# A change to a kernel

A Trainium2 kernel in Tile. Each change is traced through the code before it is run; then its result is given, and at the end why.

## The inputs

The reference program's inputs, by name, type and shape:

~~~text
x: float32 [64, 128, 512]
fside_16xSxS_0: float32 [16, 128, 128]
cond_64: float32 [64, 64]
mask_BxS_bk0: bool [64, 128]
mask_BxS_bf1: bool [64, 128]
L0_cond_g_in: float32 [512]
L0_cond_null_attn_bias: float32 [16]
L0_cond_Wq: float32 [512, 1024]
L0_cond_Wkv: float32 [512, 128]
L0_cond_Wo: float32 [1024, 512]
L0_cond_g_out: float32 [512]
L1_cond_g_norm: float32 [512]
L1_cond_Wq: float32 [512, 1024]
L1_cond_Wkv: float32 [512, 128]
L1_cond_q_scale: float32 [64]
L1_cond_k_scale: float32 [64]
L1_cond_null_attn_bias: float32 [16]
L1_cond_w0: float32 [1, 512]
L1_cond_b0: float32 [512]
L1_cond_g0: float32 [512]
L1_cond_w1: float32 [512, 512]
L1_cond_b1: float32 [512]
L1_cond_g1: float32 [512]
L1_cond_w2: float32 [512, 16]
L1_cond_b2: float32 [16]
L1_cond_Wout: float32 [1024, 512]
L1_cond_g_out: float32 [512]
~~~

## The kernel

This version passes the check below. Parts that the changes do not touch are left out, as marked.

~~~python
from contextlib import ExitStack
import concourse.bass as bass
import concourse.tile as tile
from concourse import mybir
from concourse.masks import make_identity
from concourse._compat import with_exitstack
F32 = mybir.dt.float32
F32R = mybir.dt.float32r
I32 = mybir.dt.int32
U8 = mybir.dt.uint8
AF = mybir.ActivationFunctionType
ALU = mybir.AluOpType
AX = mybir.AxisListType
PSUM = bass.MemoryType.PSUM
P = 128
S = 128
DIM = 512
H = 16
DH = 64
NC = DIM // P
NP = H // 2
NQ = H * DH
WC = 18 * DH
BANKS = (
# ... lines 25 to 27 left out
KEYC = (16 * DH, 0)
VALC = (17 * DH, DH)
QHEADS = (((14, 16),), ((0, 4), (4, 8), (8, 12), (12, 16)))
QCOLS = (((0, 16, 0),), ((0, 16, 2 * DH),))
HQ = S // 2
KC = 3 * HQ
KN = KC + 2
NT = 4
SQ = 32
NS = S // SQ
SCALED = (1, 3)
MB = 2
EPS = 1e-5
NEG = -1e38
BIG = 3e38
NORM2_MIN = 1e-24
ENGINES = {
# ... lines 45 to 50 left out
def tile_two_attention_layers(ctx: ExitStack, tc: tile.TileContext, a, out: bass.AP):
    nc = tc.nc
    x = a["x"]
    B = x.shape[0]
    def pool(name, bufs, **kw):
        return ctx.enter_context(tc.tile_pool(name=name, bufs=bufs, **kw))
    const = pool("const", 1)
    def cons(shape, name, dt=F32):
        return const.tile(shape, dt, tag=name, name=name)
    wts = pool("wts", 1)
    stg = pool("stg", 1)
    p1 = pool("p1", 1)
    p2 = pool("p2", 2)
    p4 = pool("p4", 4)
    ps = pool("s", 5)
    ps_sim = pool("ps_sim", 2, space=PSUM)
    ps_tr = pool("ps_tr", 3, space=PSUM)
# ... lines 68 to 70 left out
    mid = pdr.tile([B, S, DIM], F32, tag="mid", name="mid")
    bias1 = pdr.tile([P, 4, 2, KN], F32, tag="bias1", name="bias1")
    ident = cons([P, P], "ident")
    neghalf = cons([P, 7], "neghalf")
    NB = 2
# ... lines 76 to 82 left out
    nvrow = cons([P, DH], "nvrow")
# ... lines 84 to 91 left out
    def pow_neghalf(t, n):
        nc.gpsimd.tensor_tensor(t, t, neghalf[:, 0:n], ALU.pow)
    def ln_stats(src, root=True):
        st = p4.tile([P, 6], F32, tag="st", name="st")
        nc.vector.bn_stats(st, src)
        mv = p4.tile([P, 2], F32, tag="mv", name="mv")
        nc.vector.bn_aggr(mv, st)
        rs = p4.tile([P, 1], F32, tag="rs", name="rs")
        if root:
            ln_root((mv, rs))
        return mv, rs
    def ln_root(stats):
        mv, rs = stats[0:2]
        nc.gpsimd.tensor_scalar_add(rs, mv[:, 1:2], EPS)
        pow_neghalf(rs, 1)
    def split_lo(lo, src, hi):
        nc.vector.tensor_tensor(lo, src, hi.bitcast(F32), ALU.subtract)
    def in_both(t, row):
        for m in range(2):
            nc.sync.dma_start(out=t[m * DH : (m + 1) * DH, :], in_=row[:, None])
    def null_bias(L):
        t = p1.tile([P, 4, 2], F32, tag=f"nbias{L}", name="nbias")
        rows = a[names[L][5]].rearrange("(g m t) -> m g t", m=2, t=2)
        for m in range(2):
            with nc.allow_non_contiguous_dma(reason="8 biases, once"):
                nc.sync.dma_start(
                    out=t[m * HQ : (m + 1) * HQ], in_=rows[m].partition_broadcast(HQ)
                )
        return t
    def null_halves(L, col):
        hi, lo = nulls[L]
        nc.vector.tensor_copy(hi, col)
        split_lo(lo, col, hi)
    def prep_layer(L, w, raws):
        g_in, Wq, Wkv = (a[n] for n in names[L][0:3])
        def first():
            w["gin"] = p1.tile([P, NC], F32, tag=f"gin{L}", name="gin")
            with nc.allow_non_contiguous_dma(reason="512 gains, once"):
                nc.sync.dma_start(out=w["gin"], in_=g_in.rearrange("(c p) -> p c", p=P))
            w["wh"] = wts.tile([P, NC, WC], F32R, tag=f"wh{L}", name="wh")
            w["wl"] = wts.tile([P, NC, WC], F32R, tag=f"wl{L}", name="wl")
        def load(c):
            cs = slice(c * P, (c + 1) * P)
            raw = w["raw", c] = raws(c)
            for h0, nh, n0 in QCOLS[L]:
                nc.sync.dma_start(
                    out=raw[:, n0 : n0 + nh * DH], in_=Wq[cs, h0 * DH : (h0 + nh) * DH]
                )
            nk_ = 1 if VALC[L] == KEYC[L] + DH else 2
            for n0, k0 in ((KEYC[L], 0), (VALC[L], DH))[0:nk_]:
                width = 2 * DH // nk_
                nc.sync.dma_start(out=raw[:, n0 : n0 + width], in_=Wkv[cs, k0 : k0 + width])
        def high(c, n0=0, n1=WC):
            nc.scalar.activation(
                w["wh"][:, c, n0:n1], w["raw", c][:, n0:n1], AF.Copy,
                scale=w["gin"][:, c : c + 1],
            )
        def low(c, n0=0, n1=WC):
            nc.vector.scalar_tensor_tensor(
                w["wl"][:, c, n0:n1], w["raw", c][:, n0:n1], w["gin"][:, c : c + 1],
                w["wh"][:, c, n0:n1].bitcast(F32), ALU.mult, ALU.subtract,
            )
        return first, load, high, low
    def prep_out(L, w, raws, held):
        Wo = a[names[L][3]].rearrange("(c p) m -> p c m", p=P)
        tags = ("woh", "wol") if L == 0 else ("wh0", "wl0")
        def first():
            for k, part in enumerate(("woh", "wol")):
                w[part] = wts.tile([P, NP, DIM], F32R, tag=tags[k], name=part)
        def load(m):
            w["rawo", m] = raws(m)
            nc.sync.dma_start(out=w["rawo", m], in_=Wo[:, held * m : held * m + held, :])
        def part(hp):
            return w["rawo", hp // held][:, hp % held, :]
        def high(hp):
            if "woh" not in w:
                first()
            nc.scalar.copy(w["woh"][:, hp, :], part(hp))
        def low(hp):
            split_lo(w["wol"][:, hp, :], part(hp), w["woh"][:, hp, :])
        def gain():
            w["gout"] = p1.tile([P, DIM], F32, tag="gout", name="gout")
            nc.sync.dma_start(out=w["gout"], in_=a[names[L][4]].partition_broadcast(P))
# ... lines 175 to 177 left out
    def by_column(t):
        return t.rearrange("p (c k b) -> p c b k", b=2, k=SQ)
    def columns(t):
        return t.rearrange("p (c b k) -> p c b k", b=2, k=SQ)
    def causal():
        both = p1.tile([P, KC + S], F32, tag="yn", name="causal")
# ... lines 184 to 189 left out
        for m in range(2):
            half = slice(m * HQ, (m + 1) * HQ)
            nc.sync.dma_start(out=both[half, 0:HQ], in_=rows[0:HQ, 0:HQ])
            nc.sync.dma_start(out=both[half, HQ:KC], in_=rows[HQ:S, :])
        return both[:, 0:KC]
    def load_bias0(g):
        raw = p1.tile([P, 2, KC], F32, tag=f"o{'hl'[g % 2]}{g // 2}", name="rawb")
        for m in range(2):
            heads = a["fside_16xSxS_0"][4 * g + 2 * m : 4 * g + 2 * m + 2]
            half = slice(m * HQ, (m + 1) * HQ)
            for q, c0, c1 in ((0, 0, HQ), (HQ, HQ, KC)):
                nc.sync.dma_start(
                    out=raw[half, :, c0:c1],
                    in_=heads[:, q : q + HQ, 0 : c1 - c0].rearrange("t q k -> q t k"),
                )
        return raw
    def place_null(out, nb):
        nc.scalar.copy(out[:, :, 0 :: KN - 1], nb[:, :, None].to_broadcast([P, 2, 2]))
    def bias0(raw, hidden, nb, out):
        nc.gpsimd.tensor_tensor(
            raw, raw, hidden[:, None, :].to_broadcast([P, 2, KC]), ALU.add
        )
        for t in range(2):
            nc.scalar.copy(columns(out[:, t, 1 : KC + 1]), by_column(raw[:, t, :]))
        place_null(out, nb)
    def prep_bias1():
        d = {}
        def rows():
            big = wts.tile([P, 7, DIM], F32, tag="wh1", name="rows")
            for n, name in enumerate(("w0", "b0", "g0", "b1", "g1")):
                src = a[f"L1_cond_{name}"]
                if len(src.shape) == 2:
# ... lines 222 to 224 left out
            d["w1"] = wts.tile([P, NC, DIM], F32, tag="wl1", name="w1")
# ... lines 226 to 244 left out
        def null_norm():
            nn = d["nn"] = cons([P, 1], "nn")
            nc.vector.scalar_tensor_tensor(ks2, ks2, 8.0, d["ksc"], ALU.mult, ALU.mult)
            sq = p2.tile([P, DH], F32, tag="sq", name="sq")
            nc.vector.tensor_tensor(sq, nk, nk, ALU.mult)
            nc.vector.tensor_reduce(nn, sq, AX.X, ALU.add)
        def null_root():
            nc.gpsimd.tensor_scalar_max(d["nn"], d["nn"], NORM2_MIN)
            pow_neghalf(d["nn"], 1)
        def null_key():
            col = d["nn"]
            nc.vector.scalar_tensor_tensor(
                col, col, d["q_scale"], d["k_scale"], ALU.mult, ALU.mult
            )
            nc.vector.scalar_tensor_tensor(col, col, 8.0, nkcol, ALU.mult, ALU.mult)
            null_halves(1, col)
        def position():
            posi = d["posi"] = p4.tile([P, 1], I32, tag="posi", name="posi")
            nc.gpsimd.iota(posi, [[0, 1]], base=0, channel_multiplier=1)
        def first():
            d["h"] = p1.tile([P, 2, DIM], F32, tag="work", name="h0")
            h = d["h"][:, 0, :]
            pos = p4.tile([P, 1], F32, tag="pos", name="pos")
            nc.vector.tensor_copy(pos, d["posi"])
            nc.vector.scalar_tensor_tensor(h, d["w0"], pos, d["b0"], ALU.mult, ALU.add)
            d["stats"] = ln_stats(h, root=False)
        def second():
            ps = d["ps"] = ps_tr.tile([P, DIM], F32, tag="tr", name="ps_h1")
            for c in range(NC):
                nc.tensor.matmul(
                    ps, d["hT", 0][:, c, :], d["w1"][:, c, :],
                    start=(c == 0), stop=(c == NC - 1),
                )
        def third():
            d["h"] = p1.tile([P, 2, DIM], F32, tag="work", name="h1")
            h = d["h"][:, 0, :]
            nc.vector.tensor_tensor(h, d["ps"], d["b1"], ALU.add)
            d["stats"] = ln_stats(h, root=False)
        def root():
            ln_root(d["stats"])
        def half(n):
            mv, rs = d["stats"]
            h = d["h"][:, 0, :]
            nc.vector.scalar_tensor_tensor(
                h, h, mv[:, 0:1], d[f"g{n}"], ALU.subtract, ALU.mult
            )
            nc.vector.tensor_scalar(h, h, rs, 0.5, ALU.mult, ALU.mult)
        def tanh():
            nc.scalar.activation(d["h"][:, 1, :], d["h"][:, 0, :], AF.Tanh)
        def silu():
            h, th = (d["h"][:, k, :] for k in range(2))
            nc.vector.scalar_tensor_tensor(h, th, 1.0, h, ALU.add, ALU.mult)
        def turn():
            ps = d["ps"] = ps_tr.tile([P, NC, P], F32, tag="tr", name="ps_hT")
            for c in range(NC):
                nc.tensor.transpose(ps[:, c, :], d["h"][:, 0, c * P : (c + 1) * P], ident)
        def turned(n):
            nc.vector.tensor_copy(d["hT", n], d["ps"])
        def table():
            pst = d["ps"] = ps_tr.tile([H, P], F32, tag="tr", name="ps_table")
            for c in range(NC):
                nc.tensor.matmul(
                    pst, d["w2"][:, c, :], d["hT", 1][:, c, :],
                    start=(c == 0), stop=(c == NC - 1),
                )
        def rows_of_table():
            work = p1.tile([P, 2, DIM], F32, tag="work", name="table")
# ... lines 312 to 314 left out
            scratch = pdr.tile([2, 8, 2 * P], F32, tag="scratch", name="scratch")
# ... lines 316 to 318 left out
            d["raw"] = wts.tile([P, 4, 2, KC], F32, tag="wh1", name="raw_bias")
            for m in range(2):
                half = d["raw"][m * HQ : (m + 1) * HQ].rearrange("p g t c -> p (g t) c")
                for c0, n in ((0, S), (S, HQ)):
                    nc.sync.dma_start(
                        out=half[:, :, c0 : c0 + n],
                        in_=bass.AP(
                            scratch.tensor, scratch.offset + m * 8 * 2 * P + HQ,
                            [[1, HQ], [2 * P, 8], [1, n]],
                        ),
                    )
            d["bias"] = wts.tile([P, 4, 2, KN], F32, tag="wl1", name="bias1")
        def in_order(g):
            for t in range(2):
                nc.scalar.copy(
                    columns(d["bias"][:, g, t, 1 : KC + 1]), by_column(d["raw"][:, g, t, ::-1])
                )
            place_null(d["bias"][:, g], d["nb"][:, g])
            nc.sync.dma_start(out=bias1[:, g], in_=d["bias"][:, g])
        steps = [("", rows), ("", null_norm), ("", null_root), ("", null_key)]
        for n in range(2):
            steps += (
                [("", position), ("DVE", first)] if n == 0
                else [("products", second), ("sums", third)]
            )
            steps += [
                ("", root), ("DVE", half, n), ("ACT", tanh), ("DVE", silu), ("turn", turn),
                ("turned", turned, n),
            ]
        steps += [("products", table), ("sums", rows_of_table)]
        return steps + [("ACT", in_order, m) for m in range(4)]
    mu8s, masked = {}, set()
    def mask_rows(L, b):
        g = b // MB
        if (L, g) not in mu8s:
            mu8 = mu8s[L, g] = p2.tile([P, MB, KC], U8, tag="mu8", name="mu8")
            rows = masks[L][g * MB : (g + 1) * MB]
            nc.sync.dma_start(out=mu8[:, :, HQ:KC], in_=rows.partition_broadcast(P))
            nc.sync.dma_start(out=mu8[:, :, 0:HQ], in_=rows[:, 0:HQ].partition_broadcast(P))
    def mask_row(L, b):
        g = b // MB
        madd = madds[g % 2]
        if (L, g) not in masked:
            masked.add((L, g))
            for k in range(MB):
                nc.gpsimd.tensor_scalar(
                    columns(madd[:, k, 1 : KC + 1]), by_column(mu8s[L, g][:, k]), -NEG, NEG,
                    ALU.mult, ALU.add,
                )
        return madd[:, b % MB, :]
    class Duo:
        def __init__(self, d):
            self.d = d
            self.done = set()
            self.x, self.ps, self.q = {}, {}, {}
        def input(self, part, i):
            if part not in self.x:
                self.x[part] = p1.tile([P, NC, 2, P], F32R, tag=part, name=part)
            return self.x[part][:, :, i, :]
        def direct(self, n, k, chunks=None):
            w = ws[0]
            xh, xl = (self.x[part] for part in ("xh", "xl"))
            passes = ((w["wh"], xh), (w["wl"], xh), (w["wh"], xl))
            steps = chunks or [(4 * k + i) for i in range(4)]
            for i in steps:
                hp, i = divmod(i, 3 * NC)
                c, m = divmod(i, 3)
                if hp == 0 and i == 0:
                    pool_, tag = (
                        (ps_q, "q") if self.d else ((ps_sim, "sim"), (ps_sim, "sim"), (ps_tr, "tr"), (ps_y, "y"))[n]
                    )
                    self.ps[n] = pool_.tile([P, 2 - n // 3, 2, P], F32, tag=tag, name="pqT")
                lhs, rhs = passes[m]
                e = (2 * n + hp) * P
                nc.tensor.matmul(
                    self.ps[n][:, hp, :, :], lhs[:, c, e : e + P], rhs[:, c, :, :],
                    start=(i == 0 and (hp == 0 or chunks is None)),
                    stop=(i == 3 * NC - 1 and (hp == 1 - n // 3 or chunks is None)),
                )
        def queries(self, n):
            if n not in self.q:
                self.q[n] = [
                    p1.tile([P, 2, 2, 2, HQ], F32R, tag=f"qT{part}{n}", name="qT")
                    for part in "hl"
                ]
            return self.q[n]
        def parts(self, n):
            for t in self.queries(n):
                yield t.rearrange("p b f m r -> p m (b f) r")[:, 0 : 2 - n // 3]
            yield self.ps[n].rearrange("p m b (f r) -> p m (b f) r", r=HQ)
        def direct_high(self, n):
            hi, _, src = self.parts(n)
            nc.scalar.copy(hi, src)
        def direct_low(self, n):
            hi, lo, src = self.parts(n)
            split_lo(lo, src, hi)
    class Batch:
        def __init__(self, L, b, t):
            self.L, self.b, self.t = L, b, t
            self.w = ws[L]
            self.src = (x if L == 0 else mid)[b]
            self.done = set()
            self.duo = duos[b // 2] if L == 0 else None
            self.ps, self.rn = {}, {}
            self.q, self.pt_q, self.rows = {}, {}, {}
            self.sim, self.s, self.tt, self.turned = {}, {}, {}, {}
            self.pT, self.av, self.oh, self.ol = {}, {}, {}, {}
        def load(self, tag=None):
            self.x = p2.tile([P, DIM], F32, tag=tag or "x", name="x")
            nc.sync.dma_start(out=self.x, in_=self.src)
            if not tag:
                self.load_mask()
        def load_mask(self):
            mask_rows(self.L, self.b)
        def reload(self):
            self.xr = p2.tile([P, DIM], F32, tag="xr", name="xr")
            nc.sync.dma_start(out=self.xr, in_=self.src)
        def stats(self):
            self.st_x = ln_stats(self.x, root=False)
        def root(self):
            ln_root(self.st_x)
            mv, rs = self.st_x
            self.shift = p4.tile([P, 1], F32, tag="shift", name="shift")
            nc.gpsimd.tensor_scalar(self.shift, mv[:, 0:1], rs, -1.0, ALU.mult, ALU.mult)
        def norm(self):
            xn = p2.tile([P, DIM], F32, tag="xn", name="xn")
            o, i = xn, self.x
            if self.t > 3:
                o = o.rearrange("p (c b k) -> p c b k", c=NC, b=NS)
                i = i.rearrange("p (c k b) -> p c b k", c=NC, b=NS)
            nc.scalar.activation(o, i, AF.Identity, bias=self.shift, scale=self.st_x[1])
            self.x = xn
        def turn_x(self):
            if self.t < 4:
                pt = ps_tr.tile([P, NC, P], F32, tag="tr", name="pt_x")
                for c in range(NC):
                    nc.tensor.transpose(pt[:, c, :], self.x[:, c * P : (c + 1) * P], ident)
                self.xT = pt.rearrange("p c (i q) -> p i c q", q=SQ)
                return
            tt = self.tt["x"] = p2.tile([P, NS, NC, SQ], F32, tag="tt", name="tt")
            nc.vector.transpose(
                tt.rearrange("p b c i -> p c b i"),
                self.x.rearrange("p (c b k) -> p c b k", c=NC, b=NS),
            )
        def send_x(self):
            if self.t > 3:
                self.turned["x"] = pdr.tile(
                    [NS, P, NC * SQ], F32, tag=f"turnedx{self.t % 2}", name="turned"
                )
                nc.sync.dma_start(
                    out=self.turned["x"].rearrange("i (k b) n -> (i k) b n", b=NS),
                    in_=self.tt["x"].rearrange("p b c i -> p b (c i)"),
                )
        def fetch_x(self):
            if self.t > 3:
                self.xT = p1.tile([P, NS, NC, SQ], F32, tag="xT", name="xT")
                nc.sync.dma_start(
                    out=self.xT.rearrange("p i c q -> p i (c q)"),
                    in_=self.turned["x"].rearrange("i p n -> p i n"),
                )
        def input(self, part):
            if self.duo:
                return self.duo.input(part, self.b % 2)
            return p1.tile([P, NC, P], F32R, tag=part, name=part)
        def norm_high(self):
            self.xh = self.input("xh")
            nc.scalar.copy(self.by_square(self.xh), self.xT)
        def norm_low(self):
            self.xl = self.input("xl")
            engine = nc.vector if self.t < 4 else nc.gpsimd
            engine.tensor_tensor(
                self.by_square(self.xl), self.xT, self.by_square(self.xh).bitcast(F32),
                ALU.subtract,
            )
        def project(self, n, k, steps=None, columns=None):
# ... lines 494 to 498 left out
            for i in steps or range(e * k, e * k + e):
                if n not in self.ps:
                    self.ps[n] = ps_q.tile([P, nn], F32, tag="q", name="pq")
                lhs, rhs = passes[i % 3]
                c = i // 3
                nc.tensor.matmul(
                    self.ps[n][:, c0:c1], lhs[:, c, :], rhs[:, c, n0 + c0 : n0 + c1],
                    start=(i == 0), stop=(i == 3 * NC - 1),
                )
        def first_query(self, n):
            h0, h1 = QHEADS[self.L][n]
            return BANKS[self.L][n][1] - (h1 - h0) * DH if self.L else 0
        def take(self, n):
# ... lines 512 to 514 left out
            if self.L == 0:
                self.rows[n] = p1.tile([P, (h1 - h0) * DH], F32, tag="q0", name="q")
# ... lines 517 to 519 left out
            if n == 0:
                cols = [KEYC[1]] + cols
                self.rn = p4.tile([P, H + 1], F32, tag="rn", name="rn")
            rn = self.norms(n)
            for k, c in enumerate(cols):
                sq = p2.tile([P, DH], F32, tag="sq", name="sq")
# ... lines 526 to 528 left out
        def norms(self, n):
            h0, h1 = QHEADS[1][n]
            return self.rn[:, h0 + (n > 0) : h1 + 1]
        def power(self, n):
            rn = self.norms(n)
            nc.gpsimd.tensor_scalar_max(rn, rn, NORM2_MIN)
            pow_neghalf(rn, rn.shape[1])
        def part(self, columns, n, width):
            e = columns[self.L] - BANKS[self.L][n][0]
            return self.ps[n][:, e : e + width]
        def value(self):
            self.v = p4.tile([P, DH], F32, tag="v", name="v")
            nc.vector.tensor_tensor(self.v, self.part(VALC, 0, DH), nvrow, ALU.subtract)
        def early_value(self):
            self.ve = p4.tile([P, DH], F32, tag="ve", name="ve")
            nc.sync.dma_start(out=self.ve[HQ:S], in_=self.v[0:HQ])
        def key(self):
            self.mx, self.den = (
                p4.tile([P, 4, 2, 2], F32, tag=name, name=name) for name in ("mx", "den")
            )
            self.rd = p4.tile([P, 4, 2, 3], F32, tag="rd", name="rd")
            self.kd = p1.tile([P, 2, DH], F32, tag="kd", name="kd")
            k2 = self.part(KEYC, 0, DH)[:, None, :].to_broadcast([P, 2, DH])
            if self.L == 0:
                nc.vector.tensor_scalar_mul(self.kd, k2, DH**-0.5)
            else:
                nc.vector.scalar_tensor_tensor(
                    self.kd, k2, self.rn[:, 0:1],
                    ks2[:, None, :].to_broadcast([P, 2, DH]), ALU.mult, ALU.mult,
                )
        def scale(self, n):
            h0, h1 = QHEADS[1][n]
            nh = h1 - h0
            e = self.first_query(n)
            rn = self.rn[:, 1 + h0 : 1 + h1]
            self.rows[n] = p1.tile([P, nh * DH], F32, tag=("q0", "q1")[n % 2], name="q")
            nc.vector.tensor_tensor(
                self.rows[n].rearrange("p (h d) -> p h d", d=DH),
                self.ps[n][:, e:].rearrange("p (h d) -> p h d", d=DH),
                rn[:, :, None].to_broadcast([P, nh, DH]),
                ALU.mult,
            )
        def key_T(self):
            self.pk = ps_tr.tile([P, P], F32, tag="tr", name="pt_k")
            nc.tensor.transpose(self.pk, self.kd.rearrange("p t d -> p (t d)"), ident)
        def key_parts(self, t):
            half = slice(t * DH, (t + 1) * DH)
            for k in (self.kh, self.kl):
                yield columns(k[half, t, 1 : S + 1])
            yield by_column(self.pk[half, :])
        def null_part(self, t, k):
            if self.b < NB:
                half = slice(t * DH, (t + 1) * DH)
                to = (self.kh, self.kl)[k][half, t, 0 :: S + 1]
                (nc.vector.tensor_copy if k else nc.scalar.copy)(
                    to, nulls[self.L][k][half].to_broadcast([DH, 2])
                )
        def key_high(self):
            self.kh, self.kl = kbh[self.t % NB], kbl[self.t % NB]
            for t in range(2):
                hi, _, src = self.key_parts(t)
                nc.scalar.copy(hi, src)
                self.null_part(t, 0)
        def key_low(self):
            for t in range(2):
                hi, lo, src = self.key_parts(t)
                split_lo(lo, src, hi)
                self.null_part(t, 1)
        def query_T(self, n):
            m = (QHEADS[self.L][n][1] - QHEADS[self.L][n][0]) // 2
            pt = self.pt_q[n] = ps_tr.tile([P, m, P], F32, tag="tr", name="pt_q")
            for k in range(m):
                nc.tensor.transpose(pt[:, k, :], self.rows[n][:, k * P : (k + 1) * P], ident)
        def query_parts(self, n):
            if self.L == 0:
                for t in self.duo.queries(3):
                    yield t[:, self.b % 2, :, 1, :]
                yield self.pt_q[n].rearrange("p m (f r) -> p (m f) r", r=HQ)
                return
            if n not in self.q:
                part = "hl"[self.t % 2]
                self.q[n] = p1.tile([P, 2, 2, 2, HQ], F32R, tag=f"qT{part}{n}", name="qT")
            for k in range(2):
                yield self.q[n][:, k].rearrange("p f m r -> p m f r")
            yield self.pt_q[n].rearrange("p m (f r) -> p m f r", r=HQ)
        def query_high(self, n):
            hi, _, src = self.query_parts(n)
            nc.scalar.copy(hi, src)
        def query_low(self, n):
            hi, lo, src = self.query_parts(n)
            split_lo(lo, src, hi)
        def mask(self):
            self.mrow = mask_row(self.L, self.b)
        def bias_mask(self, g):
            s = self.s[g] = ps.tile([P, 2, KN], F32, tag="s", name="s")
            nc.gpsimd.tensor_tensor(
                s, self.w["bias", g], self.mrow[:, None, :].to_broadcast([P, 2, KN]), ALU.add,
            )
        def query(self, g, f):
            for k in range(2):
                t = self.duo.q[g][k][:, self.b % 2, f] if self.L == 0 else self.q[g][:, k, f]
                yield t.rearrange("p m r -> p (m r)")
        def logits(self, g):
            sim = self.sim[g] = ps_sim.tile([P, 2 * (KN + 2)], F32, tag="sim", name="sim")
            for f in range(2):
                qh, ql = self.query(g, f)
                kh, kl = (k[:, :, 0 : HQ * (f + 1) + 2] for k in (self.kh, self.kl))
                o = self.of_half(sim, f)
                nc.tensor.matmul(o, qh, kh, start=True, stop=False)
                nc.tensor.matmul(o, qh, kl, start=False, stop=False)
                nc.tensor.matmul(o, ql, kh, start=False, stop=True)
        def of_half(self, sim, f):
            o = sim[:, 0 : 2 * (HQ + 2)] if f == 0 else sim[:, 2 * (HQ + 2) :]
            return o.rearrange("p (t k) -> p t k", t=2)
        def keys(self, f):
            return slice((HQ + 1) * f, HQ + 1 + f * (S + 1))
        def peak(self, g):
            for f in range(2):
                for t in range(2):
                    s = self.s[g][:, t, self.keys(f)]
                    nc.vector.tensor_tensor_reduce(
                        s, self.of_half(self.sim[g], f)[:, t, f : (HQ + 1) * (f + 1)], s, -1.0,
                        BIG, ALU.add, ALU.min, self.mx[:, g, t, f : f + 1],
                    )
        def exps(self, g):
            for f in range(2):
                for t in range(2):
                    s = self.s[g][:, t, self.keys(f)]
                    nc.scalar.activation(
                        s, s, AF.Exp, bias=self.mx[:, g, t, f : f + 1], scale=-1.0,
                        accum_out=self.den[:, g, t, f : f + 1],
                    )
        def recip(self, g):
            den, rd = self.den[:, g], self.rd[:, g]
            nc.vector.reciprocal(rd[:, :, 0:1], den[:, :, 0:1])
            nc.vector.reciprocal(rd[:, :, 1:3], den[:, :, 1:2].to_broadcast([P, 2, 2]))
        def by_scale(self, g):
            return self.L == 1 and g in SCALED
        def weigh_scaled(self, g):
            if self.by_scale(g):
                for f in range(2):
                    for t in range(2):
                        s = self.s[g][:, t, 1 + f * HQ : 1 + HQ + f * S]
                        nc.scalar.activation(s, s, AF.Copy, scale=self.rd[:, g, t, f : f + 1])
        def weigh(self, g):
            if not self.by_scale(g):
                s = self.s[g][:, :, 1 : KC + 1].rearrange("p t (c k) -> p t c k", k=HQ)
                nc.gpsimd.tensor_tensor(
                    s, s, self.rd[:, g, :, :, None].to_broadcast([P, 2, 3, HQ]), ALU.mult
                )
        def turn(self, g):
            h, e = divmod(g, 2)
            if h not in self.tt:
                self.tt[h] = p2.tile([P, 6, 2, 2, SQ], F32, tag="tt", name="tt")
            nc.vector.transpose(
                self.tt[h][:, :, e].rearrange("p b t i -> p t b i"),
                self.s[g][:, :, 1 : KC + 1].rearrange("p t (b k) -> p t b k", k=SQ),
            )
        def send(self, h):
            self.turned[h] = pdr.tile(
                [3, P, 2, 4 * SQ], F32, tag=f"turned{h}{self.t % 2}", name="turned"
            )
            nc.sync.dma_start(
                out=self.turned[h].rearrange("c p b n -> p c (b n)"),
                in_=self.tt[h].rearrange("p (c b) g t i -> p c (b g t i)", b=2),
            )
        def fetch(self, h):
            if not self.pT:
                self.pT["early"] = p1.tile([P, 4, 4 * SQ], F32, tag="pTe", name="pTe")
            self.pT[h] = p1.tile([P, 4, 4 * SQ], F32, tag=f"pT{h}", name="pT")
            early = self.pT["early"][h * HQ : (h + 1) * HQ]
            for c, to in ((0, early), (1, self.pT[h][0:HQ]), (2, self.pT[h][HQ:S])):
                nc.sync.dma_start(
                    out=to,
                    in_=self.turned[h][c].rearrange("(i k) b n -> (k b) i n", i=NS),
                )
        def product(self, h, f, v, w):
            for t in range(2):
                nc.tensor.matmul(
                    self.av[h][t * DH : (t + 1) * DH, :, f, :], v,
                    w.rearrange("p (m i) (g t q) -> p t g m i q", m=2, t=2, q=SQ)[:, t]
                    .rearrange("p g m i q -> p g (m i) q"),
                    start=True, stop=True,
                )
        def values(self, h):
            self.av[h] = ps_tr.tile([P, 4, 2, HQ], F32, tag="tr", name="av")
            self.product(h, 1, self.v, self.pT[h])
        def values_early(self):
            for h, v in enumerate((self.v, self.ve)):
                half = slice(h * HQ, (h + 1) * HQ)
                self.product(h, 0, v[half], self.pT["early"][half])
        def by_square(self, o):
            return o.rearrange("p c (i q) -> p i c q", q=SQ)
        def values_high(self, h):
            self.oh[h] = p1.tile([P, 4, 2, HQ], F32R, tag=f"oh{h}", name="oh")
            nc.scalar.activation(self.oh[h], self.av[h], AF.Identity, bias=nvcol)
        def values_low(self, h):
            self.ol[h] = p1.tile([P, 4, 2, HQ], F32R, tag=f"ol{h}", name="ol")
            nc.vector.scalar_tensor_tensor(
                self.ol[h], self.av[h], nvcol, self.oh[h].bitcast(F32), ALU.add, ALU.subtract
            )
        def output(self, c):
            w = self.w
            if c == 0:
                self.y = ps_y.tile([P, DIM], F32, tag="y", name="y")
            oh, ol = (
                o[c // 4][:, c % 4].rearrange("p f r -> p (f r)") for o in (self.oh, self.ol)
            )
            for k, (lhs, rhs) in enumerate(((oh, w["woh"]), (oh, w["wol"]), (ol, w["woh"]))):
                nc.tensor.matmul(
                    self.y, lhs, rhs[:, c, :],
                    start=(c == 0 and k == 0), stop=(c == NP - 1 and k == 2),
                )
        def out_stats(self):
            self.st = ln_stats(self.y, root=False)
        def out_root(self):
            ln_root(self.st)
        def out_norm(self):
            self.yn = p1.tile([P, DIM], F32, tag="yn", name="yn")
            nc.vector.scalar_tensor_tensor(
                self.yn, self.y, self.st[0][:, 0:1], self.w["gout"], ALU.subtract, ALU.mult
            )
        def residual(self):
            nc.vector.scalar_tensor_tensor(
                self.xr, self.yn, self.st[1], self.xr, ALU.mult, ALU.add
            )
        def store(self):
            nc.sync.dma_start(out=(mid if self.L == 0 else out)[self.b], in_=self.xr)
# ... lines 757 to 759 left out
    def do(item, step):
        if step not in item.done:
            item.done.add(step)
            name, *args = step
            getattr(item, name)(*args)
    def begin():
        w = ws[0]
        raw = wts.tile([P, NC, WC], F32, tag="wh1", name="raw")
        rawo = wts.tile([P, NP, DIM], F32, tag="wl1", name="rawo")
        first, load, high, low = prep_layer(0, w, lambda c: raw[:, c, :])
        outs = prep_out(0, w, lambda m: rawo[:, 4 * m : 4 * m + 4, :], 4)
        duo, pair, more = duos[0], items[0][0:2], items[0][2:4]
        def do_all(which, *steps):
            for step in steps:
                for b in which:
                    do(b, (step,))
        def load_x(which, tag):
            for b in which:
                b.load(tag)
                b.done.add(("load",))
        load_x(pair, "x")
        load(0)
        first()
        nc.sync.dma_start(out=nk, in_=a["cond_64"][0].partition_broadcast(P))
        load(1)
# ... lines 785 to 791 left out
        nb = null_bias(0)
        nc.sync.dma_start(out=nvrow, in_=a["cond_64"][1].partition_broadcast(P))
        hidden = causal()
        rawb = [load_bias0(g) for g in range(4)]
        outs["first"]()
        for m in range(2):
            outs["load"](m)
        nc.gpsimd.memset(neghalf, -0.5)
        sq = p2.tile([P, DH], F32, tag="sq", name="sq")
# ... lines 801 to 813 left out
        def direct(n, *steps):
            duo.direct(n, None, [
                3 * NC * hp + 3 * c + m for hp in range(2 - n // 3) for c, m in steps
            ])
        half = NC // 2
        for m in ((0,), (1, 2)):
            for c in range(half):
                for n in range(NT):
                    direct(n, *((c, k) for k in m))
        do_all(more, "stats", "root", "norm")
        for n in range(NT):
            direct(n, *((c, m) for c in range(half, NC) for m in range(3)))
            for k in range(6 - 3 * (n // 3)):
                duo.done.add(("direct", n, k))
# ... lines 828 to 846 left out
        for g in range(4):
            w["bias", g] = wts.tile([P, 2, KN], F32, tag=f"bias{g}", name="bias0")
            bias0(rawb[g], hidden, nb[:, g], w["bias", g])
        return outs
    STEPS = (
        (
# ... lines 853 to 884 left out
            (3.86796, 0, ("weigh", 1)), (3.87293, 0, ("turn", 1)), (3.87790, 0, ("send", 0)),
            (3.88287, 0, ("fetch", 0)), (3.88785, 0, ("bias_mask", 2)),
            (3.89282, 0, ("logits", 2)), (3.89779, 0, ("peak", 2)), (3.90276, 0, ("exps", 2)),
            (3.90773, 0, ("recip", 2)), (3.91271, 0, ("weigh", 2)), (3.91768, 0, ("turn", 2)),
            (3.92265, 0, ("bias_mask", 3)), (3.92762, 0, ("logits", 3)),
            (3.93260, 0, ("peak", 3)), (3.93757, 0, ("exps", 3)), (3.94254, 0, ("recip", 3)),
            (3.94751, 0, ("weigh", 3)), (3.95249, 0, ("turn", 3)), (3.95746, 0, ("send", 1)),
            (3.96243, 0, ("fetch", 1)), (3.96740, 0, ("values", 0)),
            (3.97238, 0, ("values", 1)), (3.97735, 0, ("values_early",)),
            (3.98232, 0, ("values_high", 0)), (3.98729, 0, ("values_low", 0)),
            (3.99227, 0, ("values_high", 1)), (3.99724, 0, ("values_low", 1)),
            (4.00221, 0, ("output", 0)), (4.00718, 0, ("output", 1)),
            (4.01215, 0, ("output", 2)), (4.01713, 0, ("output", 3)),
            (4.02210, 0, ("output", 4)), (4.02707, 0, ("output", 5)),
            (4.03204, 0, ("output", 6)), (4.03702, 0, ("output", 7)),
# ... lines 900 to 912 left out
            (4.19613, 1, ("weigh", 1)), (4.20110, 1, ("turn", 1)), (4.20608, 1, ("send", 0)),
            (4.21105, 1, ("fetch", 0)), (4.21602, 1, ("bias_mask", 2)),
            (4.22099, 1, ("logits", 2)), (4.22597, 1, ("peak", 2)), (4.23094, 1, ("exps", 2)),
            (4.23591, 1, ("recip", 2)), (4.24088, 1, ("weigh", 2)), (4.24586, 1, ("turn", 2)),
            (4.25083, 1, ("bias_mask", 3)), (4.25580, 1, ("logits", 3)),
            (4.26077, 1, ("peak", 3)), (4.26575, 1, ("exps", 3)), (4.27072, 1, ("recip", 3)),
            (4.27569, 1, ("weigh", 3)), (4.28066, 1, ("turn", 3)), (4.28564, 1, ("send", 1)),
            (4.29061, 1, ("fetch", 1)), (4.29558, 1, ("values", 0)),
            (4.30055, 1, ("values", 1)), (4.30552, 1, ("values_early",)),
            (4.31050, 1, ("values_high", 0)), (4.31547, 1, ("values_low", 0)),
            (4.32044, 1, ("values_high", 1)), (4.32541, 1, ("values_low", 1)),
            (4.33039, 1, ("output", 0)), (4.33536, 1, ("output", 1)),
            (4.34033, 1, ("output", 2)), (4.34530, 1, ("output", 3)),
            (4.35028, 1, ("output", 4)), (4.35525, 1, ("output", 5)),
            (4.36022, 1, ("output", 6)), (4.36519, 1, ("output", 7)),
# ... lines 928 to 931 left out
        (
# ... lines 933 to 956 left out
            (7.74818, ("weigh", 1)), (7.75636, ("turn", 1)), (7.76455, ("send", 0)),
            (7.77273, ("fetch", 0)), (7.78091, ("bias_mask", 2)), (7.78909, ("logits", 2)),
            (7.79727, ("peak", 2)), (7.80545, ("exps", 2)), (7.81364, ("recip", 2)),
            (7.82182, ("weigh_scaled", 2)), (7.83000, ("weigh", 2)), (7.83818, ("turn", 2)),
            (7.84636, ("bias_mask", 3)), (7.85455, ("logits", 3)), (7.86273, ("peak", 3)),
            (7.87091, ("exps", 3)), (7.87909, ("recip", 3)), (7.88727, ("weigh_scaled", 3)),
            (7.89545, ("weigh", 3)), (7.90364, ("turn", 3)), (7.91182, ("send", 1)),
            (7.92000, ("fetch", 1)), (7.92818, ("values", 0)), (7.93636, ("values", 1)),
            (7.94455, ("values_early",)), (7.95273, ("values_high", 0)),
            (7.96091, ("values_low", 0)), (7.96909, ("values_high", 1)),
            (7.97727, ("values_low", 1)), (7.98545, ("output", 0)), (7.99364, ("output", 1)),
            (8.00182, ("output", 2)), (8.01000, ("output", 3)), (8.01818, ("output", 4)),
            (8.02636, ("output", 5)), (8.03455, ("output", 6)), (8.04273, ("output", 7)),
            (8.05091, ("out_stats",)), (8.05909, ("out_norm",)), (8.06727, ("out_root",)),
            (8.07545, ("reload",)), (8.08364, ("residual",)), (8.09182, ("store",)),
        ),
    )
    OUT_STEPS = (
# ... lines 975 to 988 left out
    SPAN = (32.5, 17.0)
    START = (0, B // 2 * SPAN[0] + 106.105)
    ROOM = 0.0
    plan = []
    def at(L, time, f, *args):
        plan.append((START[L] + time, f, *args))
    for d, duo in enumerate(duos):
        for time, i, step in STEPS[0]:
            at(0, (d + time) * SPAN[0], do, duo if i < 0 else items[0][2 * d + i], step)
    for b, item in enumerate(items[1]):
        for time, step in STEPS[1]:
            at(1, (b + time) * SPAN[1], do, item, step)
    with tc.manual_schedule(engines=ENGINES):
# ... lines 1002 to 1004 left out
        def with_room(time, steps):
            for kind, f, *args in steps:
                if kind in ("turn", "products"):
                    time += (ROOM - time) % SPAN[0]
                else:
                    time += 0.01 if kind in ("turned", "sums") else 5
                at(0, time, f, *args)
            return time
        time = with_room(5 * SPAN[0], prep_bias1())
        first, load, high, low = prep_layer(
            1, ws[1], lambda c: stg.tile([P, WC], F32, tag="stage", name="raw")
        )
        steps = [("", first)]
        for c in range(NC):
            steps += [
# ... lines 1020 to 1023 left out
        def rawo(m):
            held, tag = (p1, "work") if m % 2 else (stg, "stage")
            return held.tile([P, 2, DIM], F32, tag=tag, name="rawo")
        outs1 = prep_out(1, ws[1], rawo, 2)
        for m in range(2):
            at(0, time, outs1["load"], m)
        def bias(g):
            ws[1]["bias", g] = wts.tile([P, 2, KN], F32, tag=f"bias{g}", name="bias")
            nc.sync.dma_start(out=ws[1]["bias", g], in_=bias1[:, g])
# ... lines 1033 to 1037 left out
_INS = [
# ... lines 1039 to 1045 left out
def kernel(**inputs):
# ... lines 1047 to 1053 left out
    for name in _INS:
        arr = _np.ascontiguousarray(inputs[name])
        arrays[f"in_{name}_dram"] = arr
        args[name] = nc.dram_tensor(
            f"in_{name}_dram", arr.shape, _mybir.dt.from_np(arr.dtype), kind="ExternalInput"
        ).ap()
    out = nc.dram_tensor(
# ... lines 1061 to 1067 left out
~~~

## The check

Each version is built for the chip and then run in the instruction-level simulator with its race detector on. The run must end, and the outputs must be finite and agree with the reference within bounds. A version can fail by a data race, a semaphore race, a deadlock, NaN or inf, wrong values, a read of memory that it has not written, or a refusal by the build. The simulator fills memory that was never written with NaN and refuses most reads of bytes that still belong to an earlier tile. Tile gives a tile its slot at its first write; tiles of one tag take their slots in the order in which the code first writes them, while other ready work may be reordered; a deadlock over slots is found when the kernel is built.

## Change 1, to the kernel above

~~~diff
--- before.py
+++ after.py
@@ -422,7 +422,7 @@
             self.ps, self.rn = {}, {}
             self.q, self.pt_q, self.rows = {}, {}, {}
             self.sim, self.s, self.tt, self.turned = {}, {}, {}, {}
-            self.pT, self.av, self.oh, self.ol = {}, {}, {}, {}
+            self.oh, self.ol = {}, {}
         def load(self, tag=None):
             self.x = p2.tile([P, DIM], F32, tag=tag or "x", name="x")
             nc.sync.dma_start(out=self.x, in_=self.src)
@@ -537,11 +537,16 @@
             e = columns[self.L] - BANKS[self.L][n][0]
             return self.ps[n][:, e : e + width]
         def value(self):
-            self.v = p4.tile([P, DH], F32, tag="v", name="v")
-            nc.vector.tensor_tensor(self.v, self.part(VALC, 0, DH), nvrow, ALU.subtract)
+            self.v = p4.tile([P, 2, DH], F32, tag="v", name="v")
+            for f in range(2):
+                half = slice(f * HQ, (f + 1) * HQ)
+                nc.vector.tensor_tensor(
+                    self.v[half, f], self.part(VALC, 0, DH)[half], nvrow[half], ALU.subtract
+                )
         def early_value(self):
-            self.ve = p4.tile([P, DH], F32, tag="ve", name="ve")
-            nc.sync.dma_start(out=self.ve[HQ:S], in_=self.v[0:HQ])
+            for f in range(2):
+                here, there = (slice(k * HQ, (k + 1) * HQ) for k in (f, 1 - f))
+                nc.sync.dma_start(out=self.v[there, f], in_=self.v[here, f])
         def key(self):
             self.mx, self.den = (
                 p4.tile([P, 4, 2, 2], F32, tag=name, name=name) for name in ("mx", "den")
@@ -693,30 +698,24 @@
                 in_=self.tt[h].rearrange("p (c b) g t i -> p c (b g t i)", b=2),
             )
         def fetch(self, h):
-            if not self.pT:
-                self.pT["early"] = p1.tile([P, 4, 4 * SQ], F32, tag="pTe", name="pTe")
-            self.pT[h] = p1.tile([P, 4, 4 * SQ], F32, tag=f"pT{h}", name="pT")
-            early = self.pT["early"][h * HQ : (h + 1) * HQ]
-            for c, to in ((0, early), (1, self.pT[h][0:HQ]), (2, self.pT[h][HQ:S])):
-                nc.sync.dma_start(
-                    out=to,
-                    in_=self.turned[h][c].rearrange("(i k) b n -> (k b) i n", i=NS),
-                )
-        def product(self, h, f, v, w):
-            for t in range(2):
-                nc.tensor.matmul(
-                    self.av[h][t * DH : (t + 1) * DH, :, f, :], v,
-                    w.rearrange("p (m i) (g t q) -> p t g m i q", m=2, t=2, q=SQ)[:, t]
-                    .rearrange("p g m i q -> p g (m i) q"),
-                    start=True, stop=True,
-                )
-        def values(self, h):
-            self.av[h] = ps_tr.tile([P, 4, 2, HQ], F32, tag="tr", name="av")
-            self.product(h, 1, self.v, self.pT[h])
-        def values_early(self):
-            for h, v in enumerate((self.v, self.ve)):
-                half = slice(h * HQ, (h + 1) * HQ)
-                self.product(h, 0, v[half], self.pT["early"][half])
+            if h == 0:
+                self.pT = p1.tile([P, 3, 4, 4 * SQ], F32, tag="pT", name="pT")
+            nc.sync.dma_start(
+                out=self.pT[h * HQ : (h + 1) * HQ].rearrange("p c i n -> p (c i) n"),
+                in_=self.turned[h].rearrange("c (i k) b n -> (k b) (c i) n", i=NS),
+            )
+        def values(self):
+            self.av = [ps_tr.tile([P, 4, 2, HQ], F32, tag="tr", name="av") for h in range(2)]
+            for c in (1, 2, 0):
+                for h in range(2):
+                    half = slice(h * HQ, (h + 1) * HQ)
+                    w = self.pT[half, c].rearrange("p (m i) (g t q) -> p t g m i q", m=2, t=2, q=SQ)
+                    for t in range(2):
+                        nc.tensor.matmul(
+                            self.av[h][t * DH : (t + 1) * DH, :, c > 0, :], self.v[half, c > 1],
+                            w[:, t].rearrange("p g m i q -> p g (m i) q"),
+                            start=c < 2, stop=c != 1,
+                        )
         def by_square(self, o):
             return o.rearrange("p c (i q) -> p i c q", q=SQ)
         def values_high(self, h):
@@ -889,8 +888,7 @@
             (3.92265, 0, ("bias_mask", 3)), (3.92762, 0, ("logits", 3)),
             (3.93260, 0, ("peak", 3)), (3.93757, 0, ("exps", 3)), (3.94254, 0, ("recip", 3)),
             (3.94751, 0, ("weigh", 3)), (3.95249, 0, ("turn", 3)), (3.95746, 0, ("send", 1)),
-            (3.96243, 0, ("fetch", 1)), (3.96740, 0, ("values", 0)),
-            (3.97238, 0, ("values", 1)), (3.97735, 0, ("values_early",)),
+            (3.96243, 0, ("fetch", 1)), (3.97238, 0, ("values",)),
             (3.98232, 0, ("values_high", 0)), (3.98729, 0, ("values_low", 0)),
             (3.99227, 0, ("values_high", 1)), (3.99724, 0, ("values_low", 1)),
             (4.00221, 0, ("output", 0)), (4.00718, 0, ("output", 1)),
@@ -917,8 +915,7 @@
             (4.25083, 1, ("bias_mask", 3)), (4.25580, 1, ("logits", 3)),
             (4.26077, 1, ("peak", 3)), (4.26575, 1, ("exps", 3)), (4.27072, 1, ("recip", 3)),
             (4.27569, 1, ("weigh", 3)), (4.28066, 1, ("turn", 3)), (4.28564, 1, ("send", 1)),
-            (4.29061, 1, ("fetch", 1)), (4.29558, 1, ("values", 0)),
-            (4.30055, 1, ("values", 1)), (4.30552, 1, ("values_early",)),
+            (4.29061, 1, ("fetch", 1)), (4.30055, 1, ("values",)),
             (4.31050, 1, ("values_high", 0)), (4.31547, 1, ("values_low", 0)),
             (4.32044, 1, ("values_high", 1)), (4.32541, 1, ("values_low", 1)),
             (4.33039, 1, ("output", 0)), (4.33536, 1, ("output", 1)),
@@ -961,8 +958,7 @@
             (7.84636, ("bias_mask", 3)), (7.85455, ("logits", 3)), (7.86273, ("peak", 3)),
             (7.87091, ("exps", 3)), (7.87909, ("recip", 3)), (7.88727, ("weigh_scaled", 3)),
             (7.89545, ("weigh", 3)), (7.90364, ("turn", 3)), (7.91182, ("send", 1)),
-            (7.92000, ("fetch", 1)), (7.92818, ("values", 0)), (7.93636, ("values", 1)),
-            (7.94455, ("values_early",)), (7.95273, ("values_high", 0)),
+            (7.92000, ("fetch", 1)), (7.93636, ("values",)), (7.95273, ("values_high", 0)),
             (7.96091, ("values_low", 0)), (7.96909, ("values_high", 1)),
             (7.97727, ("values_low", 1)), (7.98545, ("output", 0)), (7.99364, ("output", 1)),
             (8.00182, ("output", 2)), (8.01000, ("output", 3)), (8.01818, ("output", 4)),
~~~

### Trace

1. The hunks, in order.
- `__init__`: drops the dicts `self.pT`, `self.av`.
- `value`/`early_value`: tag "v" grows to [128, 2, 64]; two DVE subtracts on partition halves; two SBUF-to-SBUF DMAs swap halves; tag "ve" goes.
- `fetch`: one p1 tile "pT" [128, 3, 4, 128], one DMA per h from DRAM `turned[h]`; tags "pTe", "pT0", "pT1" go.
- `values`: two "tr" PSUM tiles, 12 matmuls with K=64, `start=c < 2, stop=c != 1`; `product` and `values_early` go.
- Three STEPS hunks: one `("values",)` replaces three steps.

2. Names. Who sets `self.pT` before its use? `fetch(0)` under `if h == 0`; fetch 0 (3.88287) precedes fetch 1 (3.96243) and values (3.97238). `values` sets `self.av`, and `values_high` (3.98232) follows. The steps "value" and "early_value" lie in lines left out of STEPS; both methods keep their names.

3. `value`. f=0 writes v[0:64, 0] from PSUM partitions 0:64 and `nvrow[0:64]`; f=1 writes v[64:128, 1] from partitions 64:128. One PSUM input, one SBUF input, all operands starting at the same partition. The two-quadrant hang needs two SBUF inputs; each instruction has one. The two instructions write disjoint bytes and neither reads the other's output.

4. `early_value`. f=0: here=0:64, there=64:128, so v[64:128, 0] gets keys 0..63. f=1: v[0:64, 1] gets keys 64..127. Result: v[p, f] = V[f·64 + p%64], all four quarters written. Sources are the DVE-written quarters, destinations the other two; the DMAs do not overlap and Tile makes them wait on `value`. Runs are 256 contiguous bytes.

5. `fetch` shapes. `turned[h]` is [3, 128, 2, 128]. The pattern "c (i k) b n -> (k b) (c i) n" with i=4 gives k=32. Strides in elements: n 1, b 128, p 256, c 32768. (k b): k stride 256 = 2·128, merges into 64 rows of stride 128. (c i): i stride 32·256 = 8192, c stride 32768 = 4·8192, merges into 12 of stride 8192. Source [64, 12, 128]; destination `pT[h*64:(h+1)*64]` as [64, 12, 128]. They match, and the partition comes from dim 0. `send(h)` writes all of `turned[h]`.

6. Key order. The old code put c=1 on pT[h][0:64] and c=2 on [64:128], contracted with V rows 0..127, and c=0 with V rows 0..63. Row (k b) is therefore key 2k+b within a block of 64. New: c=1 uses `self.v[half, False]` (keys 0..63), c=2 uses index True (keys 64..127), c=0 uses index False into f slot `c > 0` = 0. The mathematics agrees. The indices are Python bools, which are ints 0 and 1; the Trainium skill does not say how an access pattern takes them, so a small build risk stays open.

7. Space. "pT" is 3·4·128·4 = 6144 bytes per partition, against 3·2048 = 6144 before. "v" is 4·512 = 2048, against 4·256 for "v" plus 4·256 for "ve". No growth. Each av tile is 4·2·64·4 = 2048 bytes, one bank.

8. Written-bits, bank of av[h], quadrants of t (partitions 0:64 or 64:128). Columns: g·128 + f·64 + 0..63.
- c=1: start=True clears the bank on the two quadrants, writes the f=1 columns, sets their bits. t=1 clears only quadrants 2 and 3, leaving t=0 intact.
- c=2: start=False, f=1 columns, bits set, adds. Nothing with start lands between on that bank and quadrant: the other h has its own tile.
- c=0: start=True clears bits only, writes f=0 columns; the finished f=1 sums remain as data, as the Trainium skill's "PSUM — Partial Sum Buffer" states. The order (1, 2, 0) is what saves this, and matmuls complete in program order on TensorE. Every byte of both tiles is written before `values_high` reads it.

9. Row tiles. Do two row tiles write one bank at once? Operands for h=0 start at partition 0, for h=1 at partition 64, both with K=64: two row tiles. Sequence: (c1,h0,t0), (c1,h0,t1), (c1,h1,t0), (c1,h1,t1), (c2,h0,t0), ... av[0] is written only by row tile 0, av[1] only by row tile 64. Both tiles are live together, so they hold different banks. `lhsT` and `rhs` share `half`, so their start partitions agree; outputs start at 0 or 64. Moving size is 4·64 = 256 ≤ 512. Across the reuse of a slot, the new tile's first write waits for the ACT and DVE readers of the old one, which waited for its matmuls.

10. "tr" slots, `bufs=3`. Before, av[0] was first written at values 0, av[1] at values 1, and both stayed live through `values_early` until `values_low`. Now both are taken at one step, at the time of the old values 1 (3.97238, 4.30055, 7.93636). av[0] is taken later than before, av[1] at the same time, and the release points are unchanged. Live ranges are subsets of the old ones, first-write order av[0] then av[1]. No new slot cycle.

11. "pT" slot, `bufs=1`. This lifetime matches the old "pTe": first written at fetch 0, released after the last value matmul. Layer 0: batch 0 fetch 0 at 3.883, values 3.972; batch 1 fetch 0 at 4.211, values 4.301; next duo at 4.883. Layer 1: batch b fetch 0 at b+7.773, values at b+7.936, next fetch at b+8.773. Each fetch 0 follows the previous values in plan time. At the layer change, START[1] = (B//2)·32.5 + 106.105; last layer 0 values at (B//2 − 1 + 4.30)·32.5 = (B//2)·32.5 + 107.3; first layer 1 fetch at START[1] + 131. Ordered.

12. Removed waits. The `values_early` matmul for h=1 waited on the "ve" DMA; now c=2 for h=0 and c=1, 0 for h=1 wait on the swap DMAs. `early_value` had to precede `values_early` in code; does it precede the slightly earlier `values`? The printed steps from ("weigh", 1) up to values contain no early_value, nor do those between the old values and values_early, so it lies before. "v" in four slots now has DMA writes as well; its last reader moves earlier, from values_early to values.

13. Weighing. No certain fault came up. The riskiest new access is the accumulation across c=1 and c=2 followed by a start=True matmul in the same bank; `for c in (1, 2, 0)` with `start=c < 2` closes it, and the per-h av tile closes the row-tile collision. Remaining doubt: bool indices at build time, and fp32 64-row tiles accumulating. The forecast is that the version passes.

Verdict before the run: it passes the check (chance of passing: 80 in 100).

### Result

The version passed the check.

## Why change 1 passed

A near version failed with a data race:

~~~text
PsumBankConflict: PSUM bank conflict (core 0): PE WRITE(av_586) and the earlier PE WRITE(av_586) both use PSUM bank 4, partitions 0-31, and nothing orders them: the earlier instruction is PE instruction #153 and engine PE is only synchronized with PE instructions through #150. PSUM collision: two Tensor Engine matmuls from different row tiles (stationary operands at SBUF partitions 64 and 0, tiling mode 64x64) write the same PSUM bank quadrant (partitions 0-63 and 0-63) without ordering. The PE array runs different row tiles of one tiling mode concurrently; on trn2 this is NRT error 1004 (PSUM_COLLISION) at 4 or more fp32 columns per matmul and silently wrong sums at 1-2 columns.
[cut]
~~~

From that version to this one (the hunks that bear on the fault; one other is left out):

~~~diff
--- before.py
+++ after.py
@@ -538,9 +538,14 @@
             return self.ps[n][:, e : e + width]
         def value(self):
-            self.v = p4.tile([P, DH], F32, tag="v", name="v")
-            nc.vector.tensor_tensor(self.v, self.part(VALC, 0, DH), nvrow, ALU.subtract)
+            self.v = p4.tile([P, 2, DH], F32, tag="v", name="v")
+            for f in range(2):
+                half = slice(f * HQ, (f + 1) * HQ)
+                nc.vector.tensor_tensor(
+                    self.v[half, f], self.part(VALC, 0, DH)[half], nvrow[half], ALU.subtract
+                )
         def early_value(self):
-            self.ve = p4.tile([P, DH], F32, tag="ve", name="ve")
-            nc.sync.dma_start(out=self.ve[HQ:S], in_=self.v[0:HQ])
+            for f in range(2):
+                here, there = (slice(k * HQ, (k + 1) * HQ) for k in (f, 1 - f))
+                nc.sync.dma_start(out=self.v[there, f], in_=self.v[here, f])
         def key(self):
             self.mx, self.den = (
@@ -694,30 +699,21 @@
             )
         def fetch(self, h):
-            if not self.pT:
-                self.pT["early"] = p1.tile([P, 4, 4 * SQ], F32, tag="pTe", name="pTe")
-            self.pT[h] = p1.tile([P, 4, 4 * SQ], F32, tag=f"pT{h}", name="pT")
-            early = self.pT["early"][h * HQ : (h + 1) * HQ]
-            for c, to in ((0, early), (1, self.pT[h][0:HQ]), (2, self.pT[h][HQ:S])):
-                nc.sync.dma_start(
-                    out=to,
-                    in_=self.turned[h][c].rearrange("(i k) b n -> (k b) i n", i=NS),
-                )
+            if h == 0:
+                self.pT = p1.tile([P, 3, 4, 4 * SQ], F32, tag="pT", name="pT")
+            nc.sync.dma_start(
+                out=self.pT[h * HQ : (h + 1) * HQ].rearrange("p c i n -> p (c i) n"),
+                in_=self.turned[h].rearrange("c (i k) b n -> (k b) (c i) n", i=NS),
+            )
         def values(self):
             self.av = [ps_tr.tile([P, 4, 2, HQ], F32, tag="tr", name="av") for h in range(2)]
-            lower, upper = slice(0, HQ), slice(HQ, S)
-            early = self.pT["early"]
-            for sets in (
-                ((0, 1, self.v, self.pT[0], lower), (1, 1, self.v, self.pT[1], upper)),
-                ((1, 1, self.v, self.pT[1], lower), (0, 1, self.v, self.pT[0], upper)),
-                ((0, 0, self.v, early, lower), (1, 0, self.ve, early, upper)),
-            ):
-                first = sets[0][0:2] == (0, 1)
-                for h, f, v, w, half in sets:
+            for c in (1, 2, 0):
+                for h in range(2):
+                    half = slice(h * HQ, (h + 1) * HQ)
+                    w = self.pT[half, c].rearrange("p (m i) (g t q) -> p t g m i q", m=2, t=2, q=SQ)
                     for t in range(2):
                         nc.tensor.matmul(
-                            self.av[h][t * DH : (t + 1) * DH, :, f, :], v[half],
-                            w[half].rearrange("p (m i) (g t q) -> p t g m i q", m=2, t=2, q=SQ)
-                            [:, t].rearrange("p g m i q -> p g (m i) q"),
-                            start=first, stop=not first,
+                            self.av[h][t * DH : (t + 1) * DH, :, c > 0, :], self.v[half, c > 1],
+                            w[:, t].rearrange("p g m i q -> p g (m i) q"),
+                            start=c < 2, stop=c != 1,
                         )
         def by_square(self, o):
~~~

The weakest place is the value product. Splitting it into K=64 matmuls makes row tiles, and the late half needs two key blocks summed in one bank.

The near version summed them across row tiles: `(0, 1, self.v, self.pT[0], lower)` and later `(0, 1, self.v, self.pT[0], upper)` both write `av[0]`, and `av[1]` likewise gets `upper` and then `lower`. The message reports two writes of one av tile from stationary operands at partitions 64 and 0. It does not name h. The first such pair in code order is `av[1]` between the first two sets, so that is the likely pair.

The rule comes from the message and from the Trainium skill's "PSUM — Partial Sum Buffer": different row tiles of one tiling mode may not write one bank and quadrant at once, and queue order does not separate them. A chip would be harmed too.

Here `half = slice(h * HQ, (h + 1) * HQ)` ties both operands to h, so each `av[h]` sees one row tile. That needs all three blocks of `turned[h]` on `self.pT[h * HQ : (h + 1) * HQ]`, and both value halves on both partition halves, which `early_value` supplies. The passing kernel was protected by K=128 in `values` and one row tile per bank in `values_early`.

The order `(1, 2, 0)` finishes the sum before the next `start`.

The trace in hindsight. Step 9 decided it: "av[0] is written only by row tile 0, av[1] only by row tile 64", the very property the near version broke. Steps 4 and 5 showed the layouts that allow it, and step 8 closed the written-bits. One number is false: step 11 puts the first layer 1 fetch at START[1] + 131, but 7.77273·17 gives START[1] + 132.1; the order it claims still holds. The result settles both doubts of step 13: the bool indices build, and the 64-row sums agree in the simulator; the chip was not run. Steps 2 and 12 rested on left-out STEPS lines for `value` and `early_value`. Step 11's next fetch times (4.883, b+8.773) follow from printed times, but step 10's slot claim did not see the other "tr" users in left-out steps.

To carry over. When a change splits a K=128 matmul into K=64 pieces that accumulate in PSUM, list the stationary start partition of every matmul per bank. Matmuls of one tiling mode that write one bank and quadrant must come from one row tile, unless a wait or an explicit drain orders them, with no other `start` inside the sum.
